# A change to a kernel

A Trainium2 kernel in raw Bass. Each change is traced through the code before it is run; then its result is given, and at the end why.

## The reference

~~~python
import numpy as np
import jax
import jax.numpy as jnp
def _softmax(x, axis=-1):
    return jax.nn.softmax(x, axis=axis)
def _gelu(x):
    return jax.nn.gelu(x, approximate=True)
def _silu(x):
    return jax.nn.silu(x)
def _sigmoid(x):
    return jax.nn.sigmoid(x)
def _layernorm(x, axis=-1, eps=1e-05):
    m = jnp.mean(x, axis=axis, keepdims=True)
    v = jnp.var(x, axis=axis, keepdims=True)
    return (x - m) / jnp.sqrt(v + eps)
def _scatter_add(tgt, idx, src, axis=0):
    return tgt.at[idx].add(src)
def _segment_sum(src, seg, n):
    return jax.ops.segment_sum(src, seg, n)
kernel_name = 'mk_rec_standalone_d1_rec_r8_17ae1a'
def setup_inputs(seed: int=0):
    np.random.seed(seed)
    _w = jnp.asarray
    def _rec_inputs():
        import jax
        import jax.numpy as jnp
        _rk = jax.random.key(seed)
        r_x = -0.000104943 + 0.999951 * jax.random.normal(jax.random.fold_in(_rk, 1), (1024, 24, 1024), jnp.float32)
        return r_x
    r_x = _rec_inputs()
    def _L0_rec_setup():
        import jax, jax.numpy as jnp
        import numpy as np
        B = 1024
        T = 24
        S = 1024
        key = jax.random.key(seed)
        k1, k2, k3, k4, k5 = jax.random.split(key, 5)
        x = jax.random.normal(k1, (B, T, S), dtype=jnp.float32)
        W1 = jax.random.normal(k2, (S, T), dtype=jnp.float32) * (1.0 / np.sqrt(T))
        b1 = jax.random.normal(k3, (S,), dtype=jnp.float32) * 0.01
        W2 = jax.random.normal(k4, (S, S), dtype=jnp.float32) * (1.0 / np.sqrt(S))
        b2 = jax.random.normal(k5, (S,), dtype=jnp.float32) * 0.01
        return {'x': x, 'W1': W1, 'b1': b1, 'W2': W2, 'b2': b2}
    _L0_rec_all = _L0_rec_setup()
    _L0_rec_in = {k: v for k, v in _L0_rec_all.items() if k in ('W1', 'b1', 'W2', 'b2')}
    del _L0_rec_all
    return {'r_x': r_x, 'L0_rec_W1': _L0_rec_in['W1'], 'L0_rec_b1': _L0_rec_in['b1'], 'L0_rec_W2': _L0_rec_in['W2'], 'L0_rec_b2': _L0_rec_in['b2']}
def reference(r_x, L0_rec_W1, L0_rec_b1, L0_rec_W2, L0_rec_b2):
    import jax
    import jax.numpy as jnp
    def _L0_rec_ref(x, W1, b1, W2, b2):
        import jax, jax.numpy as jnp
        import numpy as np
        B = 1024
        T = 24
        S = 1024
        h = jax.nn.sigmoid(jnp.einsum('bts,st->bs', x, W1) + b1)
        return h @ W2.T + b2
    y = _L0_rec_ref(r_x, L0_rec_W1, L0_rec_b1, L0_rec_W2, L0_rec_b2)
    return y
_drawn_inputs = setup_inputs
def setup_inputs(seed=0):
    import zlib
    import numpy as np
    out = dict(_drawn_inputs(seed))
    spreads = {}
    factors = {'L0_rec_b1': 8.0, 'L0_rec_b2': 3.149}
    for name, (base, spread) in spreads.items():
        noise = np.random.default_rng([zlib.crc32(name.encode()), seed]).standard_normal(out[name].shape)
        drawn = base * np.exp(spread * noise) if base else spread * noise
        out[name] = jnp.asarray(drawn.astype(out[name].dtype))
    for name, factor in factors.items():
        out[name] = (out[name] * factor).astype(out[name].dtype)
    return out
~~~

## The kernel

This version passes the check below. Lines that stand in the diff are not repeated here, as marked.

~~~python
from contextlib import ExitStack
import concourse.bass as bass
from concourse import mybir
F32 = mybir.dt.float32
F32R = mybir.dt.float32r
ALU = mybir.AluOpType
ACT = mybir.ActivationFunctionType
# ... lines 8 to 19 stand in the diff
    JT = BANK // P
    SC = S // P
# ... lines 22 to 62 stand in the diff
    with ExitStack() as ctx:
        def sb(name, shape, dt=F32):
            return ctx.enter_context(nc.sbuf_tensor(name, shape, dt))
        def sem(name):
            return ctx.enter_context(nc.semaphore(name))
        ring = sb("ring", [P, RING, JT, BANK])
        nat = sb("nat", [P, NATS, HALF, BANK])
# ... lines 70 to 79 stand in the diff
        w1 = sb("w1", [P, SC * T])
        b1row = sb("b1row", [SC, P])
        b1col = sb("b1col", [P, SC])
# ... lines 83 to 89 stand in the diff
        b1_loaded = sem("b1_loaded")
        b2_loaded = sem("b2_loaded")
        b2_zeroed = sem("b2_zeroed")
        b2_rounded = sem("b2_rounded")
        b2_ready = sem("b2_ready")
        ones_ready = sem("ones_ready")
        ident_zeroed = sem("ident_zeroed")
        ident_ready = sem("ident_ready")
        set_turned = sem("set_turned")
        set_kept = sem("set_kept")
        w2_turned = sem("w2_turned")
        w_hi_ready = sem("w_hi_ready")
        w_lo_ready = sem("w_lo_ready")
        unit_turned = sem("unit_turned")
        unit_added = sem("unit_added")
        nat_weighed = sem("nat_weighed")
        nat_added = sem("nat_added")
        h_ready = sem("h_ready")
        h_hi_ready = sem("h_hi_ready")
        h_lo_ready = sem("h_lo_ready")
        tail_hi = sem("tail_hi")
        tail_lo = sem("tail_lo")
# ... lines 112 to 132 stand in the diff
        ROWS = [(0, k) for k in range(NK0)] + [(1, k) for k in range(NK)] + [(0, k) for k in range(NK0, NK)]
        W2S = {14 + 3 * m if m < SC else 58 + 3 * (m - SC): m for m in range(OH * SC)}
        @block.sync
        def _(sp):
# ... lines 137 to 159 stand in the diff
                        sp.wait_ge(w2_turned, SC)
                        sp.dma_start(y[:, :, :], w2_v[1]).then_inc(w2_loaded[1], 16)
            for n in range(OUTS):
                j, cols = out_half(n)
# ... lines 164 to 188 stand in the diff
                    pe.wait_ge(w_lo_ready, SC)
                elif q >= 2:
                    pe.wait_ge(set_kept, q - 1)
                if q == 0:
                    pe.wait_ge(b1_loaded, 16)
                    pe.transpose(pbank[0][:, 0:SC], b1row[:, :], ident[0:SC, 0:SC]).then_inc(set_turned, 1)
                    return
                if q == 1:
                    pe.wait_ge(w1_loaded, 16)
                half, k = ROWS[q - 1]
                for a in range(4):
                    row = w1[:, bass.ds((half * 4 + a) * T + k, 1)].to_broadcast([P, P])
                    mm = pe.transpose(pbank[q % 2][:, a * P:(a + 1) * P], row, ident[:, :])
                mm.then_inc(set_turned, 1)
            def turn_w2(m):
                n, c = divmod(m, SC)
                if c == 0:
                    pe.wait_ge(w2_loaded[n], 16)
                    pe.wait_ge(set_kept, (EARLY, SETN)[n])
                if m >= 2:
                    pe.wait_ge(w_lo_ready, m - 1)
# ... lines 210 to 249 stand in the diff
                    mm.then_inc(out_summed, 1)
            pe.wait_ge(ident_ready, 1)
            for i in range(NS):
                for v in range(len(units[i])):
                    turn_unit(i, v)
                    if i == 0 and v in SETS:
# ... lines 256 to 293 stand in the diff
                    nc.vector.scalar_tensor_tensor(out=total, in0=bank, scalar=weight, in1=total,
                                                   op0=ALU.mult, op1=ALU.add).then_inc(unit_added, 1)
            def split_w2(m):
                n, c = divmod(m, SC)
                cols = slice(n * BANK, (n + 1) * BANK)
# ... lines 299 to 330 stand in the diff
            for p in (0, 32):
                act.dma_start(h[p:p + 1, 0:OH, :], b2.rearrange("(a h n) -> a h n", a=1, n=BANK)).then_inc(b2_loaded, 16)
            def keep_set(q):
                act.wait_ge(set_turned, q + 1)
                if q == 0:
                    nc.scalar.copy(b1col[:, :], pbank[0][:, 0:SC]).then_inc(set_kept, 1)
                    return
                half, k = ROWS[q - 1]
                nc.scalar.copy(w1all[:, k, half * BANK:(half + 1) * BANK], pbank[q % 2][:, :]).then_inc(set_kept, 1)
            def high_w2(m):
                n, c = divmod(m, SC)
                act.wait_ge(w2_turned, m + 1)
                nc.scalar.copy(w_hi[:, c, n * BANK:(n + 1) * BANK], pbank[m % 2][:, :]).then_inc(w_hi_ready, 1)
            act.wait_ge(b2_loaded, 32)
            act.wait_ge(b2_zeroed, 1)
            for p in (0, 32):
                nc.scalar.copy(b2x[p:p + 1, :].rearrange("a (h n) -> a h n", n=BANK),
                               h[p:p + 1, 0:OH, :]).then_inc(b2_rounded, 1)
            for q in range(EARLY):
                keep_set(q)
            for m in range(SC):
                high_w2(m)
            for q in range(EARLY, SETN):
# ... lines 354 to 388 stand in the diff
            pool.wait_ge(ident_zeroed, 1)
            nc.gpsimd.affine_select(out=ident[:, :], in_=ident[:, :], compare_op=ALU.not_equal, fill=1.0, base=0,
                                    pattern=[[-1, P]], channel_multiplier=1).then_inc(ident_ready, 1)
            nc.gpsimd.memset(b2x[:, :].bitcast(F32), 0.0).then_inc(b2_zeroed, 1)
            nc.gpsimd.memset(ones[:, :].bitcast(F32), 1.0).then_inc(ones_ready, 1)
            pool.wait_ge(ones_ready, 1)
            pool.wait_ge(b2_zeroed, 1)
            pool.wait_ge(b2_rounded, 2)
            low = b2x[32:33, :].rearrange("a (h n) -> a h n", n=BANK)
            nc.gpsimd.tensor_tensor(low, h[32:33, 0:OH, :], low.bitcast(F32), ALU.subtract).then_inc(b2_ready, 1)
# ... lines 399 to 430 stand in the diff
    import concourse.bacc as bacc
    from concourse.bass_utils import run_bass_kernel_spmd as run
    nc = bacc.Bacc("TRN2", target_bir_lowering=False, num_devices=1)
    arrays, args = {}, []
    for name in _INS:
        a = np.ascontiguousarray(inputs[name])
        arrays[f"in_{name}"] = a
        args.append(nc.dram_tensor(f"in_{name}", a.shape, mybir.dt.from_np(a.dtype), kind="ExternalInput").ap())
    rows, cols = inputs["r_x"].shape[0], inputs["L0_rec_W2"].shape[0]
    args.append(nc.dram_tensor("out_y", (rows, cols), F32, kind="ExternalOutput").ap())
    rec_kernel(nc, *args)
    r = run(nc, [arrays], core_ids=[0])
    return r.results[0]["out_y"]
~~~

## The check

Each version is built for the chip and then run in the instruction-level simulator with its race detector on. The run must end, and the outputs must be finite and agree with the reference within bounds. A version can fail by a data race, a semaphore race, a deadlock, NaN or inf, wrong values, a read of memory that it has not written, or a refusal by the build. The simulator fills memory that was never written with NaN and refuses most reads of bytes that still belong to an earlier tile. The race detector takes semaphore waits and drains, with what follows from them, as order. Queue order serves between TensorE's matmuls and transposes, except in the row-tile case below; on another engine it does not order a compute instruction's write after an earlier compute instruction's read, whatever the distance. It also counts as data races, when nothing orders them, two engines on one PSUM bank and 32-partition quadrant, reads included; two matmuls from different row tiles of one tiling mode into one bank and quadrant; and two Pool instructions in which different Q7 cores both read or both write the same 16 partitions, the cores being counted from each operand's start partition. A wait on an engine's compute instruction covers its earlier compute instructions. Most reads of SBUF or PSUM bytes last written under another tensor's name are refused, padding included.

## Change 1, to the kernel above

~~~diff
--- before.py
+++ after.py
@@ -8,12 +8,13 @@
 P = 128
 BANK = 512
 STAGES = (
-    (0, 0, 4, 4, (2, 3, 5, 7, 9, 11, 13, 15, 17, 18), "keep"),
-    (0, 4, 4, 6, (0, 2, 3, 5, 6, 8, 9, 11, 12, 14, 15, 17), "last"),
-    (4, 0, 3, 6, (0, 2, 3, 5, 6, 8, 9, 11, 12, 14, 15, 17), "keep"),
-    (4, 3, 3, 6, (0, 2, 3, 5, 6, 8, 9, 11, 12, 14, 15, 17), "add"),
-    (4, 6, 2, 6, (0, 2, 3, 5, 6, 8, 9, 11, 12, 13), "last"),
+    (0, 0, 4, 0, (2, 3, 5, 7, 9, 11, 13, 15, 17, 18), "keep"),
+    (0, 4, 6, 0, (0, 2, 3, 5, 6, 8, 9, 11, 12, 14, 15, 17), "last"),
+    (4, 0, 6, 6, (0, 2, 3, 5, 6, 8, 9, 11, 12, 14, 18, 20, 21, 23), "keep"),
+    (4, 4, 6, 10, (1, 3, 4, 6, 7, 9, 11, 13), "last"),
 )
+CUT = 2
+NC = 4
 def rec_kernel(nc, x, W1, b1, W2, b2, out):
     B, T, S = x.shape
     O = W2.shape[0]
@@ -22,41 +23,66 @@
     OH = O // BANK
     NS = len(STAGES)
     LAST = NS - 1
-    CMAX = 4
     RING = 5
     NATS = 6
     XBANKS = 6
+    REST = 12
     assert (B, T, S, O) == (2 * BANK, 24, 1024, 1024)
-    chunks = [s[2] for s in STAGES]
-    pools = [s[3] for s in STAGES]
+    pools = [s[2] for s in STAGES]
+    splits = [s[3] for s in STAGES]
     fate = [s[5] for s in STAGES]
     NK0, NK = pools[0], max(pools)
     HALF = JT // 2
+    halves = [[(0, CUT), (CUT, JT - CUT)] if r else [(0, JT)] for r in splits]
+    loads = [[(t, 0, JT) for t in range(pools[i], T - splits[i])] for i in range(NS)]
+    for i in range(NS):
+        loads[i] += [(t, *half) for half in halves[i] for t in range(T - splits[i], T) if splits[i]]
     units = []
     for i in range(NS):
-        order = [("x", t, c) for t in range(pools[i], T - 2) for c in range(chunks[i])]
-        order += [("n", 0, c) for c in range(chunks[i])]
-        order += [("x", t, c) for t in range(T - 2, T) for c in range(chunks[i])]
+        order = []
+        for t, row, n in loads[i]:
+            if t == T - 2:
+                order += [("n", 0, c, row, n) for c in range(NC)]
+            order += [("x", t, c, row, n) for c in range(NC)]
         units.append(order)
     first_unit = [sum(len(o) for o in units[:i]) for i in range(NS)]
     UNITS = sum(len(o) for o in units)
-    first_h = [sum(chunks[:i]) for i in range(NS)]
+    sums = [[(c, *half) for half in halves[i] for c in range(NC)] for i in range(NS)]
+    sums[LAST] = [(c, 0, CUT) for c in range(NC)] + [(c, j, 1) for j in range(CUT, JT) for c in range(NC)]
+    first_sum = [sum(len(o) for o in sums[:i]) for i in range(NS)]
+    TAIL = NC
     OUTS = OH * JT
     kept_at = [OUTS * sum(f == "keep" for f in fate[:i]) for i in range(NS)]
     added_at = [OUTS * sum(f != "keep" for f in fate[:i]) for i in range(NS)]
-    item_of, item_end = {}, []
+    SUBS = JT // min(CUT, JT - CUT)
+    held, use_end, signals = {}, [], {}
     for i in range(NS):
-        for t in range(pools[i], T):
-            item_of[i, t] = len(item_end)
-            item_end.append(first_unit[i] + units[i].index(("x", t, chunks[i] - 1)))
+        for v, (t, row, n) in enumerate(loads[i]):
+            if v and n < JT and loads[i][v - 1][2] == n and held[i, loads[i][v - 1][0], loads[i][v - 1][1]][1] + 2 <= JT // n:
+                sub = held[i, loads[i][v - 1][0], loads[i][v - 1][1]][1] + 1
+            else:
+                use_end.append(0)
+                sub = 0
+            use = len(use_end) - 1
+            signals[use % RING, sub] = signals.get((use % RING, sub), 0) + 16
+            held[i, t, row] = (use, sub, signals[use % RING, sub])
+            use_end[use] = first_unit[i] + units[i].index(("x", t, NC - 1, row, n))
     parts = [(i, k, f) for i in range(NS) for k in range(pools[i]) for f in range(2)]
     first_part = [2 * sum(pools[:i]) for i in range(NS)]
-    def sum_turned(i):
-        return first_unit[i] + units[i].index(("n", 0, chunks[i] - 1)) + 1
+    def sum_turned(i, f):
+        return first_unit[i] + max(v for v, u in enumerate(units[i])
+                                   if u[0] == "n" and u[3] < (f + 1) * HALF and u[3] + u[4] > f * HALF) + 1
     def sums_made(m):
         return m + 1 - 2 * (parts[m][0] + 1)
-    def chunk_end(i, c):
-        return first_unit[i] + max(v for v, u in enumerate(units[i]) if u[2] == c) + 1
+    def sum_end(i, p):
+        c, row, n = sums[i][p]
+        return first_unit[i] + max(v for v, u in enumerate(units[i]) if u[2] == c and u[3] <= row < u[3] + u[4]) + 1
+    def sum_of(i, c, j):
+        return max(p for p, (sc, row, n) in enumerate(sums[i]) if sc == c and row <= j < row + n)
+    def unit_before(i, v):
+        c, row, n = units[i][v][2:]
+        same = [w for w in range(v) if units[i][w][2] == c and units[i][w][3] < row + n and units[i][w][3] + units[i][w][4] > row]
+        return same[-1] if same else None
     x_v = x.rearrange("(j p) t s -> p j t s", p=P)
     out_v = out.rearrange("(j p) o -> p j o", p=P)
     w2_v = W2.rearrange("(h j p) s -> h p j s", p=P, j=JT)
@@ -70,10 +96,10 @@
         w_hi = sb("w_hi", [P, SC, O], F32R)
         w_lo = sb("w_lo", [P, SC, O], F32R)
         y = sb("y", [P, JT, O])
-        acc = sb("acc", [P, CMAX, BANK])
-        h = sb("h", [P, CMAX, BANK])
-        h_hi = sb("h_hi", [P, CMAX, BANK], F32R)
-        h_lo = sb("h_lo", [P, CMAX, BANK], F32R)
+        acc = sb("acc", [P, NC, BANK])
+        h = sb("h", [P, NC, BANK])
+        h_hi = sb("h_hi", [P, NC, BANK], F32R)
+        h_lo = sb("h_lo", [P, NC, BANK], F32R)
         w1all = sb("w1all", [P, NK, S])
         b2x = sb("b2x", [P, O], F32R)
         ones = sb("ones", [P, P], F32R)
@@ -83,7 +109,7 @@
         ident = sb("ident", [P, P])
         xbank = [ctx.enter_context(nc.psum_tensor(f"xbank{n}", [P, BANK], F32)) for n in range(XBANKS)]
         pbank = [ctx.enter_context(nc.psum_tensor(f"pbank{n}", [P, BANK], F32)) for n in range(2)]
-        x_loaded = [sem(f"x_loaded{n}") for n in range(RING)]
+        x_loaded = [[sem(f"x_loaded{n}_{k}") for k in range(SUBS)] for n in range(RING)]
         nat_loaded = [sem(f"nat_loaded{n}") for n in range(NATS)]
         w2_loaded = [sem(f"w2_loaded{n}") for n in range(OH)]
         w1_loaded = sem("w1_loaded")
@@ -112,21 +138,47 @@
         out_summed = sem("out_summed")
         part_kept = sem("part_kept")
         y_added = sem("y_added")
-        group_stored = sem("group_stored")
+        group_stored = [sem(f"group_stored{n}") for n in range(2)]
         stored = sem("stored")
         block = ctx.enter_context(nc.Block())
         def out_half(n):
             j, oh = divmod(n, OH)
             return j, slice(oh * BANK, (oh + 1) * BANK)
         def steps_of(i):
-            return 3 * chunks[i] + (fate[i] == "keep")
-        def steps_due(i, v):
-            steps = OUTS * steps_of(i - 1)
-            lead = 2 * chunks[i]
-            span = len(units[i]) * (4 if i < LAST else 3) // 5 - lead
-            return max(0, min(steps, -(-(v - lead + 1) * steps // span)))
-        def outs_due(i, v):
-            return steps_due(i, v) // steps_of(i - 1)
+            return 3 * NC + (fate[i] == "keep")
+        def part_end(i):
+            return first_unit[i] + max(v for v, u in enumerate(units[i]) if u[3] == 0) + 1
+        FIRST = OUTS * steps_of(0) + OUTS * steps_of(1)
+        AHEAD = 16
+        LATE = 8
+        HEAD = OH * CUT * steps_of(LAST)
+        STRETCHES = (
+            (OUTS * steps_of(0), first_unit[1] + 2 * NC, first_unit[1] + len(units[1]) * 4 // 5),
+            (OUTS * steps_of(1), first_unit[2] + 2 * NC, part_end(2) + NC),
+            (AHEAD, part_end(2) + 2 * NC, first_unit[3]),
+            (OUTS * steps_of(2) - AHEAD - LATE, first_unit[3], part_end(3)),
+            (LATE, part_end(3), part_end(3) + 2 * NC),
+            (HEAD - REST, part_end(3) + 2 * NC, UNITS),
+        )
+        tiles_to = [0]
+        for order in units:
+            for unit in order:
+                tiles_to.append(tiles_to[-1] + unit[4])
+        def steps_due(u):
+            due = 0
+            for steps, a, b in STRETCHES:
+                if u >= a:
+                    due += -(-steps * (tiles_to[min(u + 1, b)] - tiles_to[a]) // (tiles_to[b] - tiles_to[a]))
+            return due
+        def steps_to(outs):
+            return sum(steps_of(g // OUTS) for g in range(outs))
+        def out_end(g):
+            i, n = divmod(g, OUTS)
+            if any(n == OH * row for row, _ in halves[i]):
+                return steps_to(g + 1) + 2 * NC + (fate[i] == "keep")
+            return steps_to(g + 1)
+        def outs_due(u):
+            return sum(out_end(g) <= steps_due(u) for g in range((NS - 1) * OUTS + OH * CUT))
         EARLY, SETN = 1 + NK0, 1 + 2 * NK
         SETS = {4 + q: q for q in range(EARLY)}
         SETS.update({38 + 2 * q: EARLY + q for q in range(SETN - EARLY)})
@@ -137,23 +189,23 @@
             sp.dma_start(w1[:, :].rearrange("p (c t) -> p c t", t=T),
                          W1.rearrange("(c p) t -> p c t", p=P)).then_inc(w1_loaded, 16)
             m = 0
-            for i, (j0, c0, n, _, places, _) in enumerate(STAGES):
-                for at in range(T - pools[i]):
+            for i, (j0, c0, _, _, places, _) in enumerate(STAGES):
+                for at, (t, row, n) in enumerate(loads[i]):
                     if at in places:
                         s, k, f = parts[m]
                         if m >= NATS and parts[m - NATS][1] < pools[parts[m - NATS][0]] - 1:
                             sp.wait_ge(nat_added, sums_made(m - NATS + 2))
                         elif m >= NATS:
-                            sp.wait_ge(unit_turned, sum_turned(parts[m - NATS][0]))
-                        sj, sc, sn = STAGES[s][0] + HALF * f, STAGES[s][1], STAGES[s][2]
-                        sp.dma_start(nat[:, m % NATS, :, :sn * P],
-                                     x_v[:, sj:sj + HALF, k, sc * P:(sc + sn) * P]).then_inc(nat_loaded[m % NATS], 16)
+                            sp.wait_ge(unit_turned, sum_turned(parts[m - NATS][0], parts[m - NATS][2]))
+                        sj, sc = STAGES[s][0] + HALF * f, STAGES[s][1]
+                        sp.dma_start(nat[:, m % NATS, :, :],
+                                     x_v[:, sj:sj + HALF, k, sc * P:(sc + NC) * P]).then_inc(nat_loaded[m % NATS], 16)
                         m += 1
-                    q = item_of[i, pools[i] + at]
-                    if q >= RING:
-                        sp.wait_ge(unit_turned, item_end[q - RING] + 1)
-                    sp.dma_start(ring[:, q % RING, :, :n * P],
-                                 x_v[:, j0:j0 + JT, pools[i] + at, c0 * P:(c0 + n) * P]).then_inc(x_loaded[q % RING], 16)
+                    use, sub, _ = held[i, t, row]
+                    if use >= RING and sub == 0:
+                        sp.wait_ge(unit_turned, use_end[use - RING] + 1)
+                    sp.dma_start(ring[:, use % RING, sub * n:(sub + 1) * n, :],
+                                 x_v[:, j0 + row:j0 + row + n, t, c0 * P:(c0 + NC) * P]).then_inc(x_loaded[use % RING][sub], 16)
                     if i == 0 and at == 1:
                         sp.dma_start(y[:, :, :], w2_v[0]).then_inc(w2_loaded[0], 16)
                     if i == 0 and at == 13:
@@ -164,25 +216,28 @@
                 sp.wait_ge(y_added, added_at[LAST] + n + 1)
                 sp.dma_start(out_v[:, JT + j, cols], y[:, j, cols]).then_inc(stored, 16)
             sp.wait_ge(stored, 16 * OUTS)
-            sp.wait_ge(group_stored, 16 * JT)
+            sp.wait_ge(group_stored[0], 32)
+            sp.wait_ge(group_stored[1], 32)
         @block.tensor
         def _(pe):
             def turn_unit(i, v):
                 u = first_unit[i] + v
-                kind, t, c = units[i][v]
+                kind, t, c, row, n = units[i][v]
                 if u >= XBANKS:
                     pe.wait_ge(unit_added, u + 1 - XBANKS)
                 end = first_part[i] + 2 * pools[i]
-                if kind == "x" and c == 0:
-                    pe.wait_ge(x_loaded[item_of[i, t] % RING], 16 * (item_of[i, t] // RING + 1))
-                elif kind == "n" and c == 0:
-                    pe.wait_ge(nat_added, sums_made(end - 1))
-                for j in range(JT):
+                if kind == "x":
+                    use, sub, value = held[i, t, row]
+                    if c == 0:
+                        pe.wait_ge(x_loaded[use % RING][sub], value)
+                elif c == 0:
+                    pe.wait_ge(nat_added, sums_made(end - 2 + (row + n - 1) // HALF))
+                for a in range(n):
                     if kind == "x":
-                        tile = ring[:, item_of[i, t] % RING, j, c * P:(c + 1) * P]
+                        tile = ring[:, use % RING, sub * n + a, c * P:(c + 1) * P]
                     else:
-                        tile = nat[:, (end - 2 + j // HALF) % NATS, j % HALF, c * P:(c + 1) * P]
-                    mm = pe.transpose(xbank[u % XBANKS][:, j * P:(j + 1) * P], tile, ident[:, :])
+                        tile = nat[:, (end - 2 + (row + a) // HALF) % NATS, (row + a) % HALF, c * P:(c + 1) * P]
+                    mm = pe.transpose(xbank[u % XBANKS][:, a * P:(a + 1) * P], tile, ident[:, :])
                 mm.then_inc(unit_turned, 1)
             def turn_set(q):
                 if q == EARLY:
@@ -210,40 +265,43 @@
                 for j in range(JT):
                     mm = pe.transpose(pbank[m % 2][:, j * P:(j + 1) * P], y[:, j, c * P:(c + 1) * P], ident[:, :])
                 mm.then_inc(w2_turned, 1)
-            def product_step(i, k):
-                nch, per, bias = chunks[i], steps_of(i), int(fate[i] == "keep")
+            def product_step(step):
+                i = max(s for s in range(NS) if steps_to(OUTS * s) <= step)
+                per, bias = steps_of(i), int(fate[i] == "keep")
+                half = max(r for r, (row, _) in enumerate(halves[i]) if steps_to(OUTS * i) + OH * row * per <= step)
+                row = halves[i][half][0]
+                k = step - steps_to(OUTS * i) - OH * row * per
+                high = 2 * NC + bias
                 n, r = divmod(k, per)
-                high = 2 * nch + bias
                 if k < 2 * high:
                     n, r = divmod(k, high)
                 elif k < 2 * per:
-                    n, r = (k - 2 * high) // nch, high + (k - 2 * high) % nch
+                    n, r = (k - 2 * high) // NC, high + (k - 2 * high) % NC
+                first = n == 0
+                n += OH * row
                 j, cols = out_half(n)
                 if r == 0:
                     if i == 0 and n == 0:
                         pe.wait_ge(w_lo_ready, OH * SC)
                         pe.wait_ge(b2_ready, 1)
                         pe.wait_ge(ones_ready, 1)
-                    if n >= 2 and fate[i] == "keep":
-                        pe.wait_ge(part_kept, kept_at[i] + n - 1)
-                    if n >= 2 and fate[i] != "keep":
-                        pe.wait_ge(y_added, added_at[i] + n - 1)
-                    if n < 2 and i > 0 and fate[i - 1] == "keep":
-                        pe.wait_ge(part_kept, kept_at[i] - 1 + n)
-                    if n < 2 and i > 0 and fate[i - 1] != "keep":
-                        pe.wait_ge(y_added, added_at[i] - 1 + n)
+                    back, at = divmod(OUTS * i + n - 2, OUTS)
+                    if back >= 0 and fate[back] == "keep":
+                        pe.wait_ge(part_kept, kept_at[back] + at + 1)
+                    if back >= 0 and fate[back] != "keep":
+                        pe.wait_ge(y_added, added_at[back] + at + 1)
                 rows = slice(j * P, (j + 1) * P)
                 if r < bias:
                     pe.matmul(pbank[n % 2][:, :], ones[:, :], b2x[:, cols], start=True, stop=False)
                     return
                 if r < high:
                     c, a, w = (r - bias) // 2, h_hi, (w_hi, w_lo)[(r - bias) % 2]
-                    if n == 0:
-                        pe.wait_ge(h_hi_ready, first_h[i] + c + 1)
+                    if first:
+                        pe.wait_ge(h_hi_ready, first_sum[i] + sum_of(i, c, j) + 1)
                 else:
                     c, a, w = r - high, h_lo, w_hi
-                    if n == 0:
-                        pe.wait_ge(h_lo_ready, first_h[i] + c + 1)
+                    if first:
+                        pe.wait_ge(h_lo_ready, first_sum[i] + sum_of(i, c, j) + 1)
                 mm = pe.matmul(pbank[n % 2][:, :], a[:, c, rows], w[:, STAGES[i][1] + c, cols],
                                start=r == 0, stop=r == per - 1)
                 if r == per - 1:
@@ -256,38 +314,36 @@
                         turn_set(SETS[v])
                     if i == 0 and v in W2S:
                         turn_w2(W2S[v])
-                    if i > 0:
-                        for k in range(steps_due(i, v - 1) if v else 0, steps_due(i, v)):
-                            product_step(i - 1, k)
-            for c in range(chunks[LAST]):
-                for n in range(OUTS):
-                    j, cols = out_half(n)
-                    if c == 0 and n < 2:
-                        pe.wait_ge(y_added, added_at[LAST] - 1 + n)
-                    if c == 0 and n >= 2:
-                        pe.wait_ge(unit_added, UNITS - XBANKS + n - 2 + 1)
+                    for step in range(steps_due(first_unit[i] + v - 1), steps_due(first_unit[i] + v)):
+                        product_step(step)
+            for step in range(steps_due(UNITS - 1), steps_to(OUTS * LAST + OH * CUT)):
+                product_step(step)
+            for n in range(OH * CUT, OUTS):
+                j, cols = out_half(n)
+                bank = xbank[(UNITS + n - OH * CUT) % XBANKS]
+                pe.wait_ge(unit_added, UNITS - XBANKS + n - OH * CUT + 1)
+                for c in range(NC):
                     if n % OH == 0:
-                        pe.wait_ge(tail_lo, c * JT + j + 1)
-                    bank = pbank[n] if n < 2 else xbank[(UNITS + n - 2) % XBANKS]
+                        pe.wait_ge(tail_lo, sum_of(LAST, c, j) - TAIL + 1)
                     for k, (a, w) in enumerate(((h_hi, w_hi), (h_hi, w_lo), (h_lo, w_hi))):
                         mm = pe.matmul(bank[:, :], a[:, c, j * P:(j + 1) * P], w[:, STAGES[LAST][1] + c, cols],
-                                       start=c == 0 and k == 0, stop=c == chunks[LAST] - 1 and k == 2)
-                    if c == chunks[LAST] - 1:
-                        mm.then_inc(out_summed, 1)
+                                       start=c == 0 and k == 0, stop=c == NC - 1 and k == 2)
+                mm.then_inc(out_summed, 1)
         @block.vector
         def _(dve):
             def add_unit(i, v):
                 u = first_unit[i] + v
-                kind, t, c = units[i][v]
-                bank, total = xbank[u % XBANKS][:, :], acc[:, c, :]
+                kind, t, c, row, n = units[i][v]
+                bank, total = xbank[u % XBANKS][:, :n * P], acc[:, c, row * P:(row + n) * P]
                 weight = w1[:, bass.ds((STAGES[i][1] + c) * T + t, 1)]
                 dve.wait_ge(unit_turned, u + 1)
-                if v < chunks[i]:
-                    if i > 0 and c < chunks[i - 1]:
-                        dve.wait_ge(h_ready, first_h[i - 1] + c + 1)
+                before = unit_before(i, v)
+                if before is None:
+                    if i > 0:
+                        dve.wait_ge(h_ready, first_sum[i - 1] + sum_of(i - 1, c, JT - 1) + 1)
                     nc.vector.tensor_scalar(total, bank, weight, None, ALU.mult).then_inc(unit_added, 1)
                     return
-                dve.wait_ge(unit_added, u - chunks[i] + 1)
+                dve.wait_ge(unit_added, first_unit[i] + before + 1)
                 if kind == "n":
                     nc.vector.tensor_tensor(total, bank, total, ALU.add).then_inc(unit_added, 1)
                 else:
@@ -299,32 +355,47 @@
                 dve.wait_ge(w_hi_ready, m + 1)
                 nc.vector.tensor_tensor(w_lo[:, c, cols], pbank[m % 2][:, :], w_hi[:, c, cols].bitcast(F32),
                                         ALU.subtract).then_inc(w_lo_ready, 1)
+            def low_part(i, p):
+                c, row, n = sums[i][p]
+                rows = slice(row * P, (row + n) * P)
+                dve.wait_ge(h_hi_ready, first_sum[i] + p + 1)
+                nc.vector.tensor_tensor(h_lo[:, c, rows], h[:, c, rows], h_hi[:, c, rows].bitcast(F32),
+                                        ALU.subtract).then_inc(h_lo_ready, 1)
+            lows = {}
+            for i in range(NS):
+                if splits[i]:
+                    lows.update({part_end(i) + NC + 2 * c: (i, c) for c in range(NC)})
+                if i < LAST:
+                    lows.update({first_unit[i + 1] + NC + 2 * c: (i, len(sums[i]) - NC + c) for c in range(NC)})
             def add_out(i, n, bank):
                 j, cols = out_half(n)
                 dve.wait_ge(out_summed, OUTS * i + n + 1)
-                dve.wait_ge(part_kept, kept_at[i])
-                if i > 0 and fate[i - 1] == "add":
-                    dve.wait_ge(y_added, added_at[i - 1] + n + 1)
+                dve.wait_ge(part_kept, kept_at[i - 1] + n + 1)
                 nc.vector.tensor_tensor(y[:, j, cols], bank[:, :], y[:, j, cols], ALU.add).then_inc(y_added, 1)
             dve.wait_ge(w1_loaded, 16)
             for i in range(NS):
                 for v in range(len(units[i])):
+                    u = first_unit[i] + v
                     add_unit(i, v)
                     if i == 0 and v - 2 in W2S:
                         split_w2(W2S[v - 2])
-                    if i > 0 and fate[i - 1] != "keep" and v >= 2:
-                        for n in range(outs_due(i, v - 2), outs_due(i, v - 1)):
-                            add_out(i - 1, n, pbank[n % 2])
-            for c in range(chunks[LAST]):
-                for j in range(JT):
-                    rows = slice(j * P, (j + 1) * P)
-                    dve.wait_ge(h_ready, first_h[LAST] + c * JT + j + 1)
-                    nc.vector.tensor_copy(h_hi[:, c, rows], h[:, c, rows]).then_inc(tail_hi, 1)
-                    dve.wait_ge(tail_hi, c * JT + j + 1)
-                    nc.vector.tensor_tensor(h_lo[:, c, rows], h[:, c, rows], h_hi[:, c, rows].bitcast(F32),
-                                            ALU.subtract).then_inc(tail_lo, 1)
-            for n in range(OUTS):
-                add_out(LAST, n, pbank[n] if n < 2 else xbank[(UNITS + n - 2) % XBANKS])
+                    if u in lows:
+                        low_part(*lows[u])
+                    for g in range(outs_due(u - 2), outs_due(u - 1)):
+                        if fate[g // OUTS] != "keep":
+                            add_out(g // OUTS, g % OUTS, pbank[g % 2])
+            for p in range(TAIL, len(sums[LAST])):
+                c, j, _ = sums[LAST][p]
+                rows = slice(j * P, (j + 1) * P)
+                dve.wait_ge(h_ready, first_sum[LAST] + p + 1)
+                nc.vector.tensor_copy(h_hi[:, c, rows], h[:, c, rows]).then_inc(tail_hi, 1)
+                dve.wait_ge(tail_hi, p - TAIL + 1)
+                nc.vector.tensor_tensor(h_lo[:, c, rows], h[:, c, rows], h_hi[:, c, rows].bitcast(F32),
+                                        ALU.subtract).then_inc(tail_lo, 1)
+            for g in range(outs_due(UNITS - 2), OUTS * LAST + OH * CUT):
+                add_out(LAST, g - OUTS * LAST, pbank[g % 2])
+            for n in range(OH * CUT, OUTS):
+                add_out(LAST, n, xbank[(UNITS + n - OH * CUT) % XBANKS])
         @block.scalar
         def _(act):
             act.dma_start(b1row[:, :], b1.rearrange("(c p) -> c p", p=P)).then_inc(b1_loaded, 16)
@@ -354,35 +425,48 @@
                 keep_set(q)
             for m in range(SC, OH * SC):
                 high_w2(m)
-            def sigmoid(i, c, rows):
+            def keep_out(i, n):
+                j, cols = out_half(n)
+                if i == 2 and n == 0:
+                    act.wait_ge(group_stored[0], 32)
+                if i == 2 and n == OUTS // 2:
+                    act.wait_ge(group_stored[1], 32)
+                act.wait_ge(out_summed, OUTS * i + n + 1)
+                nc.scalar.copy(y[:, j, cols], pbank[n % 2][:, :]).then_inc(part_kept, 1)
+            def store_tile(j):
+                act.wait_ge(y_added, OH * (j + 1))
+                act.dma_start(out_v[:, j, :], y[:, j, :]).then_inc(group_stored[j // 2], 16)
+            def sigmoid(i, p):
+                c, row, n = sums[i][p]
+                rows = slice(row * P, (row + n) * P)
+                act.wait_ge(unit_added, sum_end(i, p))
                 nc.scalar.activation(h[:, c, rows], acc[:, c, rows], ACT.Sigmoid,
                                      bias=b1col[:, bass.ds(STAGES[i][1] + c, 1)]).then_inc(h_ready, 1)
+                if i < LAST or p < TAIL:
+                    act.wait_ge(h_ready, first_sum[i] + p + 1)
+                    nc.scalar.copy(h_hi[:, c, rows], h[:, c, rows]).then_inc(h_hi_ready, 1)
             act.wait_ge(set_kept, 1)
             act.wait_ge(b2_ready, 1)
+            kept = 0
             for i in range(NS):
-                if i > 0 and fate[i - 1] == "keep":
-                    for n in range(OUTS):
-                        j, cols = out_half(n)
-                        if i > 1 and n == 0:
-                            act.wait_ge(group_stored, 16 * JT)
-                        act.wait_ge(out_summed, OUTS * (i - 1) + n + 1)
-                        nc.scalar.copy(y[:, j, cols], pbank[n % 2][:, :]).then_inc(part_kept, 1)
-                if i == 2:
-                    for j in range(JT):
-                        act.wait_ge(y_added, OH * (j + 1))
-                        act.dma_start(out_v[:, j, :], y[:, j, :]).then_inc(group_stored, 16)
-                if i > 0:
-                    act.wait_ge(h_lo_ready, first_h[i])
-                    act.wait_ge(out_summed, OUTS * i)
-                for c in range(chunks[i]):
-                    act.wait_ge(unit_added, chunk_end(i, c))
-                    if i < LAST:
-                        sigmoid(i, c, slice(0, BANK))
-                        act.wait_ge(h_ready, first_h[i] + c + 1)
-                        nc.scalar.copy(h_hi[:, c, :], h[:, c, :]).then_inc(h_hi_ready, 1)
-                    else:
-                        for j in range(JT):
-                            sigmoid(i, c, slice(j * P, (j + 1) * P))
+                for half, (row, n) in enumerate(halves[i]):
+                    if i == 2 and half == 0:
+                        store_tile(0)
+                        store_tile(1)
+                    if i == 3 and half == 0:
+                        store_tile(2)
+                        store_tile(3)
+                    part = [p for p, s in enumerate(sums[i]) if row <= s[1] < row + n]
+                    outs = outs_due(sum_end(i, part[0]) - 1)
+                    for g in range(kept, outs):
+                        if fate[g // OUTS] == "keep":
+                            keep_out(g // OUTS, g % OUTS)
+                    kept = outs
+                    if i > 0:
+                        act.wait_ge(h_lo_ready, min(first_sum[i], first_sum[LAST]))
+                        act.wait_ge(out_summed, OUTS * (i - 1) + OH * (row + n))
+                    for p in part:
+                        sigmoid(i, p)
         @block.gpsimd
         def _(pool):
             nc.gpsimd.memset(ident[:, :], 0.0).then_inc(ident_zeroed, 1)
@@ -399,32 +483,24 @@
             pool.wait_ge(b2_ready, 1)
             def weigh(m):
                 i, k, f = parts[m]
-                _, c0, n, _, _, _ = STAGES[i]
-                row = w1all[:, k, c0 * P:(c0 + n) * P].unsqueeze(1).to_broadcast([P, HALF, n * P])
-                slot = nat[:, m % NATS, :, :n * P]
+                c0 = STAGES[i][1]
+                row = w1all[:, k, c0 * P:(c0 + NC) * P].unsqueeze(1).to_broadcast([P, HALF, NC * P])
+                slot = nat[:, m % NATS, :, :]
                 pool.wait_ge(nat_loaded[m % NATS], 16 * (m // NATS + 1))
                 if k == 0 and f == 0 and i < 3:
                     pool.wait_ge(set_kept, (EARLY, EARLY + NK, SETN)[i])
                 nc.gpsimd.tensor_tensor(slot, slot, row, ALU.mult).then_inc(nat_weighed, 1)
             def add_sum(m):
-                i, k, _ = parts[m]
-                n = STAGES[i][2]
-                slot = nat[:, m % NATS, :, :n * P]
+                k = parts[m][1]
+                slot = nat[:, m % NATS, :, :]
                 pool.wait_ge(nat_weighed, m + 1)
                 if k > 1:
                     pool.wait_ge(nat_added, sums_made(m - 2))
-                nc.gpsimd.tensor_tensor(slot, slot, nat[:, (m - 2) % NATS, :, :n * P], ALU.add).then_inc(nat_added, 1)
-            def low_parts(i):
-                for c in range(chunks[i]):
-                    pool.wait_ge(h_hi_ready, first_h[i] + c + 1)
-                    nc.gpsimd.tensor_tensor(h_lo[:, c, :], h[:, c, :], h_hi[:, c, :].bitcast(F32),
-                                            ALU.subtract).then_inc(h_lo_ready, 1)
-            for m, (i, k, f) in enumerate(parts):
+                nc.gpsimd.tensor_tensor(slot, slot, nat[:, (m - 2) % NATS, :, :], ALU.add).then_inc(nat_added, 1)
+            for m, (_, k, _) in enumerate(parts):
                 weigh(m)
                 if k > 0:
                     add_sum(m)
-                if i > 0 and k == 1 and f == 0:
-                    low_parts(i - 1)
 _INS = ["r_x", "L0_rec_W1", "L0_rec_b1", "L0_rec_W2", "L0_rec_b2"]
 def kernel(**inputs):
     import numpy as np
~~~

### Trace

1. Hunks, in order.
- STAGES: four stages of 4 chunks, pools [4,6,6,6], splits [0,0,6,10]; `CUT`=2, `NC`=4.
- Schedule tables: `loads`, `units`, `sums`, `held`, `use_end`, `unit_before`, `sum_of`.
- Buffers `acc/h/h_hi/h_lo` keep 4 chunks; `x_loaded` becomes 5x2 semaphores, `group_stored` two.
- `STRETCHES`, `steps_due`, `out_end`, `outs_due` pace the products on `pbank`.
- SP: nat parts and ring halves. PE: half-size units, `product_step(step)`, tail on `xbank`.
- DVE: sliced `acc`, `low_part` (moved from Pool), `add_out`, tail parts.
- ACT: `keep_out`, `store_tile`, `sigmoid` per sum. Pool: `low_parts` gone.

2. Table sizes. Loads number 20, 18, 24, 28. Units number 84, 76, 104 (48+28+28) and 120 (32+44+44), so `first_unit` = 0, 84, 160, 264 and UNITS = 384. Sums number 4, 4, 8, 12, so `first_sum` = 0, 4, 8, 16. Places total 10+12+14+8 = 44, equal to 2*(4+6+6+6) parts. `kept_at` = [0,8,8,16], `added_at` = [0,0,8,8].

3. Ring halves: can two loads in flight share a semaphore? A half run has 6 or 10 loads, both even, so pairs (t18,t19), (t20,t21)... take sub 0 and sub 1 of one use, and no pair straddles the two halves. Each sub has its own semaphore and `signals` gives its running total. The slot is reused only after `sp.wait_ge(unit_turned, use_end[use - RING] + 1)`, where `use_end` is the second sub's last unit. PE reads `sub * n + a`, the rows that the DMA wrote. Closed.

4. Nat slots. Part 31 (slot 1) holds the f=1 sum of stage 2. Part 37 overwrites it at stage 3, load 3, after `sum_turned(2, 1)`, the second-half "n" units; every stage 2 x load is already issued, so SP cannot starve them. Part 36 waits on the f=0 units. Part 38 waits for `sums_made(34)` = 27, which is `add_sum(34)`. PE's second-half n unit waits `sums_made(31)` = 26 and reads slot 31%6; the first half waits 25. Last parts are issued in time: part 19 at load 14, 31 at 14, 43 at 13, all before the n units at load 16. In `weigh` and `add_sum` Pool waits only on nat and `set_kept`; stages 0, 1, 2 need 5, 11, 13 sets, matching ROWS.

5. Accumulation. The first half-unit of rows 2..3 in stage 2 must follow the last full unit of its chunk; `unit_before` tests row overlap and returns exactly that. A stage's first four units are full, so `before is None` only there. Stage 3 chunk c overwrites all rows after `h_ready` >= 8+4+c+1, which is `sigmoid(2,4+c)`; the earlier `sigmoid(2,c)` on rows 0..1 is covered too. While ACT reads rows 0..1, DVE adds rows 2..3 only.

6. Step pacing. Steps end at 104, 200, 304, 400 per stage. Stretches: 104 over [92,144), 96 over [168,240), 16 over [244,264), 80 over [264,340), 8 over [340,348), 36 over [348,384). The sum is 340, and 12 more reach `steps_to(28)` = 352. Interleaved pairs: stage 0 out 0 ends at 2*9+4 = 22, and `out_end(0)` = 13+8+1 = 22. Out 20 starts its half at 252 and ends at 274 = 265+9. Counts agree.

7. Bank reuse on `pbank`. Outs 0 and 1 have no back output, but out 0 waits `w_lo_ready` 16, which covers the W2 readers. Out 2 waits `part_kept` 1; out 16 waits `y_added` 7, out 17 waits 8; out 20 waits `part_kept` 11; outs 24 and 25 wait 15 and 16; outs 26 and 27 wait `y_added` 9 and 10. Each names the reader of the same bank two outputs back. The bank x quadrant rule of the Trainium skill's PSUM page is met: readers work on one bank while PE writes the other, and each group's `start` clears only its own bank.

8. h, h_hi, h_lo overwritten while PE reads? Stage 2 half 0 (rows 0..1) waits `out_summed` 12, the four stage 1 outputs with j 0..1; half 1 waits 16. Stage 3 waits 20, then 24. `h_lo_ready` >= 4, 8, 8, 16, 16 covers ACT's own earlier copy reads of `h` as well, through `low_part`'s wait on `h_hi_ready`. DVE's `h_lo` write follows that same chain. The tail's DVE write of `h_hi` follows `h_ready` from a sigmoid that waited `out_summed` 24 and `h_lo_ready` 16. All ordered.

9. Are PE's waits in a half sufficient beyond the first output? At local n=0 all four chunks of high and low are awaited with `sum_of`; in stage 2 half 1 these are 13+c. In stage 3 half 0 `sums` are (c,0,2), so j=1 is included. `low_part` increments arrive in order: 4, 8, 12, 16, 20 in total, matching `first_sum`.

10. Deadlock search, stage 2. ACT first waits `y_added` 4 in `store_tile(1)`; that output's steps end at 152, due near unit 196, and need only stage 1 sigmoids already run. It then reaches sigmoid(2,0) at `unit_added` 233 before DVE's low part at 240 needs it. `outs_due(232)` = 15 and `outs_due(260)` = 16 add no kept output.

11. Stage 3. `store_tile(3)` waits `y_added` 8, made by DVE at unit 240. `outs_due(336)`: due steps 216+78 = 294, so outs up to 22 are kept; `keep_out(2,6)` needs step 290, before unit 337. PE's outs 18..23 need `part_kept` up to 14, supplied in this same ACT loop. Sigmoids (3,0..3) then run at 337..340; DVE's low parts at 344..350 wait on them. `keep_out(2,7)` comes after them, in half 1 (`outs_due(380)` = 26), and PE first needs it at step 312, near unit 356. No cycle.

12. y overwrite. `keep_out(2,0)` waits `group_stored[0]` 32, both stores of tiles 0 and 1, and n=4 waits group 1. Full multiples are awaited, as the skill's DMA page requires. `add_out(3,n)` waits `part_kept` 8+n+1.

13. Tail. DVE makes parts 4..11 without waiting on PE's last outputs, then adds outs 26 and 27, then 28..31. PE's outs 28..31 use xbank 0..3 after `unit_added` 379..382, the last units of those banks. `tail_lo` values are c+1 for j=2 and c+5 for j=3. ACT's eight single-row sigmoids follow that order.

14. Legality: the new DVE subtract has SBUF operands and an F32R output, at the same start partition. Buffer sizes are unchanged. No remaining line uses `chunks`, `first_h` or `CMAX`.

15. Nothing found fails. The riskiest new access is ACT's rewrite of `h_hi` rows 0..1 while PE still works on rows 2..3 of the previous stage; `act.wait_ge(out_summed, OUTS * (i - 1) + OH * (row + n))` closes it. The forecast is a pass.

Verdict before the run: it passes the check (chance of passing: 90 in 100).

### Result

The version passed the check.

## Why change 1 passed

A near version deadlocked:

~~~text
DeadlockException: Deadlock detected!
simulate(): machine quiescent with 19 timeline(s) still parked — deadlock:
  core 0 I-2540: parked on SemWait { wait: SyncWait { sync_type: semaphore, id: 133, ant_name: Some("unit_added"), wait_mode: sem_ge_imm, wait_value: Some(362), wait_reg: None }, receive_overhead_ns: 29 }
  core 0 I-298: parked on SemWait { wait: SyncWait { sync_type: semaphore, id: 143, ant_name: Some("y_added"), wait_mode: sem_ge_imm, wait_value: Some(9), wait_reg: None }, receive_overhead_ns: 0 }
[cut]
~~~

From that version to this one:

~~~diff
--- before.py
+++ after.py
@@ -171,11 +171,13 @@
                     due += -(-steps * (tiles_to[min(u + 1, b)] - tiles_to[a]) // (tiles_to[b] - tiles_to[a]))
             return due
-        def outs_due(u):
-            due, outs = steps_due(u), 0
-            while outs < (NS - 1) * OUTS + OH * CUT and steps_to(outs + 1) <= due:
-                outs += 1
-            return outs
         def steps_to(outs):
             return sum(steps_of(g // OUTS) for g in range(outs))
+        def out_end(g):
+            i, n = divmod(g, OUTS)
+            if any(n == OH * row for row, _ in halves[i]):
+                return steps_to(g + 1) + 2 * NC + (fate[i] == "keep")
+            return steps_to(g + 1)
+        def outs_due(u):
+            return sum(out_end(g) <= steps_due(u) for g in range((NS - 1) * OUTS + OH * CUT))
         EARLY, SETN = 1 + NK0, 1 + 2 * NK
         SETS = {4 + q: q for q in range(EARLY)}
~~~

Most fragile is where DVE takes a product output between unit adds. In each row half that `product_step` handles, PE interleaves the first two outputs. Output 24 (stage 3, n=0) starts at step 304, and its last matmul is step 323, so 324 steps must be due; `steps_to(25)` is 316. The line `return steps_to(g + 1) + 2 * NC + (fate[i] == "keep")` gives 324.

In [348,384) one step falls due per unit, so `steps_due(u)` is u-43. The near version counted output 24 at unit 359, so DVE ran `add_out` after unit 360, with 361 units added, waiting for `out_summed` 25. PE issues that step only after turning unit 367, whose `unit_added, u + 1 - XBANKS` wait asks for 362, the value in the message. DVE cannot give it: a cycle. The instruction parked on `y_added` 9 is likely SP's first output wait. DVE's own wait is in the cut part.

Now output 24 is counted at unit 367 and added after unit 368, when PE needs only 362. The rule comes from the code: one engine's in-order stream must not wait for work that another issues only after a later item of that stream. The message confirms it.

On a chip. No chip run of this version is shown, and a pass in the simulator leaves that open.

The trace in hindsight. Step 6 comes nearest: it checks `out_end` for outputs 0 and 20 against the interleaved order. It never computes output 24, and no step sets DVE's `add_out` against the six-bank `unit_added` wait. Steps 10 and 11 trace mainly ACT's waits, so "No cycle" in step 11 is true but not shown for this pair. Step 10 has one false detail: "ACT first waits `y_added` 4"; `store_tile(0)` waits for 2 first. Step 11 is one unit off where it says that `y_added` 8 is "made by DVE at unit 240": `steps_due(238)` already rounds up to 200, so DVE adds output 15 after unit 239. Neither slip changes the verdict. The other main counts recompute correctly, among them 340 due steps, 352 to the head's end, and 294 due at unit 336. The result settles the deadlock doubt in the simulator.

To carry over. When one engine's in-order stream mixes item work with waits for another engine's outputs, compute each output's true last step under interleaving, then compare the items already done there with the other engine's slot-reuse wait, especially for the first output of each group.
